# A change to a kernel

A Trainium2 kernel in raw Bass. Each change is traced through the code before it is run; then its result is given, and at the end why.

## The inputs

The reference program's inputs, by name, type and shape:

~~~text
x: float32 [128, 32, 256]
ctx_1024: float32 [128, 257, 256]
L0_xattn_Wq: float32 [256, 256]
L0_xattn_bq: float32 [256]
L0_xattn_Wk: float32 [256, 256]
L0_xattn_bk: float32 [256]
L0_xattn_Wv: float32 [256, 256]
L0_xattn_bv: float32 [256]
L0_attn_Wq: float32 [128, 256]
L0_attn_bq: float32 [128]
L0_attn_Wk: float32 [128, 256]
L0_attn_bk: float32 [128]
L0_attn_Wv: float32 [128, 256]
L0_attn_bv: float32 [128]
L0_attn_Wo: float32 [256, 128]
L0_attn_bo: float32 [256]
L0_ffn_w1: float32 [1024, 256]
L0_ffn_w2: float32 [256, 1024]
L1_xattn_wq: float32 [16, 16, 16]
L1_xattn_bq: float32 [16, 16]
L1_xattn_wk: float32 [16, 16, 16]
L1_xattn_bk: float32 [16, 16]
L1_xattn_wv: float32 [16, 16, 16]
L1_xattn_bv: float32 [16, 16]
L1_xattn_wo: float32 [256, 256]
L1_xattn_bo: float32 [256]
L1_attn_Wq: float32 [256, 256]
L1_attn_bq: float32 [256]
L1_attn_Wk: float32 [256, 256]
L1_attn_bk: float32 [256]
L1_attn_Wv: float32 [256, 256]
L1_attn_bv: float32 [256]
L1_ffn_router_w: float32 [8, 256]
L1_ffn_w1: float32 [8, 256, 1024]
L1_ffn_w2: float32 [8, 1024, 256]
~~~

## The kernel

This version passes the check below. Parts that the changes do not touch are left out, as marked.

~~~python
from contextlib import ExitStack
import numpy as np
import concourse.bass as bass
from concourse import mybir
F32 = mybir.dt.float32
BF16 = mybir.dt.bfloat16
U32 = mybir.dt.uint32
I32 = mybir.dt.int32
ALU = mybir.AluOpType
ACT = mybir.ActivationFunctionType
AX = mybir.AxisListType.X
P = 128
S = 32
NB = P // S
D = 256
H = D // P
KEYS = 257
KT = (KEYS - 1) // P
HD = 128
# ... lines 20 to 22 left out
HG = 2
GD = HG * DH
OWN = RG * DH
# ... lines 26 to 28 left out
EXP = 8
TOPK = 2
# ... lines 31 to 37 stand in the diff
ROWS = ["x0_bv", "a0_bo", "x1_bo", "a1_bv"]
COLS = ["x1_bq", "x1_bv", "a1_bq"]
class Signal:
    def __init__(self, handle, per):
        self.handle, self.per = handle, per
    def at(self, r, k):
        return r * self.per + k
def most_blocks(tokens):
    return (tokens * TOPK + EXP * (P - 1)) // P
def build(nc, t_in, out):
    tiles = t_in["x"].shape[0]
    tokens = tiles * P
    cap = max(1, int(1.25 * tokens / EXP * TOPK))
    blocks = most_blocks(tokens)
# ... lines 52 to 56 left out
    with top:
# ... lines 58 to 65 left out
        const, at = {}, 0
# ... lines 67 to 69 left out
        ident = const["ident"]
        ps = top.enter_context(nc.psum_tensor("ps", [P, 8, 512], F32))
# ... lines 72 to 78 left out
        logits = rt.logits
# ... lines 80 to 100 left out
        self.handle, self.names = handle, names
    def at(self, tile, name):
        return tile * len(self.names) + self.names.index(name) + 1
# ... lines 104 to 114 left out
def W(eng, s, t, k):
    eng.wait_ge(s.handle, s.at(t, k))
class Routing:
    def __init__(self, sb, sem, tiles):
        self.tiles = tiles
# ... lines 120 to 123 left out
        self.logits = sb("logits", [P, tiles, EXP])
# ... lines 125 to 127 left out
        self.rest, self.shifted, self.key = [sb("rt_" + n, [P, GROUP, EXP]) for n in ("rest", "shifted", "key")]
        self.best, self.top, self.second, self.gate_exp, self.share = [sb("rt_" + n, [P, GROUP]) for n in ("best", "top", "second", "gate_exp", "share")]
        self.where = sb("rt_where", [P, GROUP, TOPK, EXP])
        self.where_f = self.where[:].rearrange("p t k e -> p t (k e)")
        self.held = sb("rt_held", [P, GROUP, TOPK, EXP])
        self.both = sb("rt_both", [P, GROUP, EXP])
# ... lines 134 to 150 left out
def count_on_tensor(nc, pe, r, const, g, b, total):
    mm = nc.tensor.matmul
# ... lines 153 to 162 left out
        i = nc.tensor.matmul(b[0:1, k * P:(k + 1) * P], r.tab[:, k:k + 1], const["ident"][:], start=True, stop=True)
    i.then_inc(r.tab_ps, 1)
class RoutingOnVector:
    def __init__(self, nc, dve, r, const, cap, counts, logits_ok=None):
        self.v_, self.dve, self.r, self.const, self.cap, self.counts, self.logits_ok = nc.vector, dve, r, const, cap, counts, logits_ok
    def clear(self):
        r, v_ = self.r, self.v_
# ... lines 170 to 178 left out
        r, v_, dve = self.r, self.v_, self.dve
# ... lines 180 to 183 left out
        r, v_, dve = self.r, self.v_, self.dve
# ... lines 185 to 187 left out
        r, v_, dve = self.r, self.v_, self.dve
# ... lines 189 to 191 left out
        r, v_, dve = self.r, self.v_, self.dve
# ... lines 193 to 195 left out
        r, v_, dve = self.r, self.v_, self.dve
# ... lines 197 to 199 left out
        r, v_, dve = self.r, self.v_, self.dve
# ... lines 201 to 203 left out
        r, v_, dve = self.r, self.v_, self.dve
# ... lines 205 to 207 left out
        r, v_, dve = self.r, self.v_, self.dve
# ... lines 209 to 211 left out
        r, v_, dve = self.r, self.v_, self.dve
# ... lines 213 to 215 left out
        r, v_, dve = self.r, self.v_, self.dve
# ... lines 217 to 219 left out
        r, v_, dve = self.r, self.v_, self.dve
# ... lines 221 to 223 left out
        r, v_, dve = self.r, self.v_, self.dve
# ... lines 225 to 230 left out
        r, v_, dve = self.r, self.v_, self.dve
# ... lines 232 to 234 left out
        r, v_, dve = self.r, self.v_, self.dve
# ... lines 236 to 238 left out
        r, v_, dve = self.r, self.v_, self.dve
        W(dve, r.routed, g, "share")
        v_.tensor_tensor(r.gate[:, 0:n, 1], r.gate_exp[:, 0:n], r.gate[:, 0:n, 0], ALU.mult).then_inc(r.routed.handle, 1)
    def where(self, g, a, n):
        r, v_, dve = self.r, self.v_, self.dve
        dve.wait_ge(r.where_ps, g + 1)
        b = self.counts(g)
        v_.tensor_copy(r.where_f[:, 0:n, :].rearrange("p t e -> p (t e)"), b[:, 0:n * TOPK * EXP]).then_inc(r.routed.handle, 1)
    def carry(self, g, a, n):
        r, v_, dve = self.r, self.v_, self.dve
# ... lines 249 to 252 left out
        r, v_, dve = self.r, self.v_, self.dve
# ... lines 254 to 256 left out
        r, v_, dve = self.r, self.v_, self.dve
# ... lines 258 to 260 left out
        r, v_, dve = self.r, self.v_, self.dve
# ... lines 262 to 264 left out
        r, v_, dve = self.r, self.v_, self.dve
# ... lines 266 to 268 left out
        r, v_, dve = self.r, self.v_, self.dve
# ... lines 270 to 272 left out
        r, v_, dve = self.r, self.v_, self.dve
# ... lines 274 to 276 left out
        r, v_, dve = self.r, self.v_, self.dve
# ... lines 278 to 280 left out
        r, v_, dve = self.r, self.v_, self.dve
# ... lines 282 to 284 left out
        r, v_, dve = self.r, self.v_, self.dve
# ... lines 286 to 288 left out
        r, v_, dve = self.r, self.v_, self.dve
# ... lines 290 to 292 left out
        r, v_, dve = self.r, self.v_, self.dve
# ... lines 294 to 304 left out
        r, v_, dve = self.r, self.v_, self.dve
# ... lines 306 to 308 left out
    def block_table(self, n, first, over, counts=None):
        r, v_, dve, const = self.r, self.v_, self.dve, self.const
# ... lines 311 to 379 left out
        r, v_, dve = self.r, self.v_, self.dve
# ... lines 381 to 383 left out
def stack_phase(nc, first, t_in, const, logits, ps, constants, consts_loaded, zero, contexts, w2, w2_in, table, table_in, tab_i, places, places_in, rt,
                xnorm, out, tiles, cap, sem, sig, sb, sb_loop):
    ident = const["ident"]
# ... lines 387 to 392 left out
    router = sb("router", [P, H, EXP])
# ... lines 394 to 403 left out
    x1_W = sb("x1_W", [P, H, D])
# ... lines 405 to 412 left out
    def small(part, name, width=1):
        return sb(f"{part}_{name}", [P, width])
    LN_OF = ("cross0", "self0", "ffn_in", "query1", "self1", "router")
# ... lines 416 to 421 left out
    xnT = {n: sb(f"{n}_normT", [P, H, P]) for n in LN_OF if n != "ffn_in"}
    ATT = ("cross0", "self0", "self1")
    qT = {n: sb(f"{n}_qT", [P, H, P]) for n in ("cross0", "self0", "query1")}
# ... lines 425 to 435 stand in the diff
    am, qs, dq = small("ffn", "absmax", 2), small("ffn", "qscale", 2), small("ffn", "dequant", 2)
    xr = small("ffn", "rounded", D)
# ... lines 438 to 440 left out
    xb3, x5, xn5 = [[both[:, q, :] for q in (0, 1)] for both in (xb3_both, x5_both, xn5_both)]
# ... lines 442 to 445 left out
    outT = [outT_both[:, q] for q in (0, 1)]
# ... lines 447 to 449 left out
    scaled = [sb(f"x1_scaled{q}", [P, OWN]) for q in (0, 1)]
# ... lines 451 to 474 left out
    C_IN, C_FIRST = (2 * NB + 1) * 16, 3 * 16
    x_saved, n_saved = [sem(f"x_saved{q}") for q in (0, 1)], [sem(f"norm_saved{q}") for q in (0, 1)]
# ... lines 477 to 503 stand in the diff
    rstd_s = {n: Steps(sem("pool_rstd_" + n), ["var", "rstd"]) for n in LN_OF}
    bias_s = {n: Steps(sem("pool_bias_" + n), ["x_bias"]) for n in ("cross0", "self0", "query1", "self1")}
    blocks_s = Steps(sem("pool_query_blocks"), ["blocks"])
# ... lines 507 to 520 left out
    def tiles_scattered(s, early):
        for g, (first, n) in enumerate(GROUPS[:IN_FIRST]):
# ... lines 523 to 525 left out
            for i, (turn, first_unit) in enumerate(places):
                if s == first + n + ROUTED_BEHIND + 4 + turn and early == first_unit:
# ... lines 528 to 537 stand in the diff
        if 0 <= t < tiles:
            W(eng, s, t, k)
    def W_bank(eng, *before):
        for t, *readers in before:
            if 0 <= t < tiles:
                for s, k in readers:
                    W(eng, s, t, k)
                return
    def unit_before(t, u, d):
# ... lines 547 to 553 stand in the diff
        name = step.__name__
        left = CLOSING.get(name, int(name in ("unit_own", "unit_scaled", "unit_turned") and unit[0] >= 2))
        if 0 <= t < tiles - left:
            step(t, *unit)
    SLOTS = range(-AHEAD, tiles + BEHIND)
    def tensor_steps(pe):
        mm = nc.tensor.matmul
        tr = nc.tensor.transpose
        def product(out, pairs):
            for n, (a, b) in enumerate(pairs):
                t = mm(out, a, b, start=n == 0, stop=n == len(pairs) - 1)
            return t
        def product_in_halves(out, pairs):
            for h in range(H):
                t = product(out[:, h * P:(h + 1) * P], [(a, b[:, h * P:(h + 1) * P]) for a, b in pairs])
            return t
        def route_counts(t):
# ... lines 571 to 573 left out
                count_on_tensor(nc, pe, rt, const, g, bank(B["rw"]), g == IN_FIRST - 1)
            if t == TABLE_AT:
                W_bank(pe, (t + 4, (act_s["cross0"], "probs")), (t - 1, (dve_s["self1"], "x5")), (t - 2, (dve_s["self1"], "x5")))
                table_rows_on_tensor(nc, pe, rt, const, 0, bank(B["rw"]))
        def W_counts(t):
            g = group_at(t, 2)
            if g is not None:
                W(pe, routed, g, "where")
            if t == TABLE_AT:
# ... lines 583 to 589 stand in the diff
            W_bank(pe, (t + 3, (dve_s["self0"], "x")), (t - 3, (dve_s["router"], "logits")))
            for h in range(H):
                i = tr(bank(B["s1_norm_T"])[:, h * P:(h + 1) * P], xn["self1"][:, h * P:(h + 1) * P], ident[:])
            i.then_inc(pe_s["self1"].handle, 1)
        def s1_q(t):
# ... lines 595 to 598 left out
        def s1_v_scores(t):
            W(pe, dve_s["self1"], t, "q")
# ... lines 601 to 612 stand in the diff
            W_bank(pe, (t + 3, (o1_ok, 2)), (t + 2, (o1_ok, 3)), (t - 1, (act_s["router"], "normT")))
            for h in range(H):
                i = tr(bank(B["ro_norm_T"])[:, h * P:(h + 1) * P], xn5[t % 2][:, h * P:(h + 1) * P], ident[:])
# ... lines 616 to 624 stand in the diff
            v_.bn_stats(st6[part][:], src).then_inc(mom_s[part].handle, 1)
# ... lines 626 to 628 left out
        def normalise(part, t, src, dst):
            W(dve, rstd_s[part], t, "rstd")
            v_.tensor_scalar(dst, src, mv[part][:, 0:1], rstd[part][:], ALU.subtract, ALU.mult).then_inc(norm_s[part].handle, 1)
        def masked_max(part, t, src, scale, mask):
            v_.scalar_tensor_tensor(masked[part][:], src, scale, mask[:], ALU.mult, ALU.add).then_inc(dve_s[part].handle, 1)
            W(dve, dve_s[part], t, "masked")
            v_.tensor_reduce(nmax[part][:], masked[part][:], AX, ALU.max, negate=True).then_inc(dve_s[part].handle, 1)
        def inverse_sum(part, t):
            W(dve, act_s[part], t, "probs")
            v_.reciprocal(rinv[part][:], rsum[part][:]).then_inc(dve_s[part].handle, 1)
        def unit_own(t, u):
            q = u % 2
            before = unit_before(t, u, 2)
# ... lines 642 to 645 left out
        def unit_turned(t, u):
            W(dve, n1_ok, t, u + 1)
            v_.transpose(outT[t % 2][:, :, u * S:(u + 1) * S], scaled[u % 2][:].rearrange("p (j c) -> p j c", j=H)).then_inc(f1_ok.handle, 1)
        def s1_x(t):
            W(dve, pe_s["self1"], t, "out")
            W(dve, bias_s["query1"], t, "x_bias")
            v_.tensor_tensor(x4[:], bank(B["s1_out"])[:, 0:D], xb3[t % 2][:], ALU.add).then_inc(dve_s["self1_in"].handle, 1)
        def s1_moments(t):
            W(dve, dve_s["self1_in"], t, "x")
            moments("self1", t, x4[:])
        def s1_norm(t):
            normalise("self1", t, x4[:], xn["self1"][:])
        def s1_qT(t):
            W(dve, pe_s["self1"], t, "q")
# ... lines 660 to 666 stand in the diff
            q = t % 2
            W(dve, pe_s["self1"], t, "values")
# ... lines 669 to 671 left out
            v_.scalar_tensor_tensor(x5[q][:], bank(B["s1_values"])[:, 0:D], rinv["self1"][:], xb["self1"][:], ALU.mult, ALU.add).then_inc(dve_s["self1"].handle, 1)
        def ro_moments(t):
            W(dve, dve_s["self1"], t, "x5")
            moments("router", t, x5[t % 2][:])
        def ro_norm(t):
            dve.wait_ge(n_saved[t % 2], (t - t % 2) * 8 + 16)
            normalise("router", t, x5[t % 2][:], xn5[t % 2][:])
# ... lines 679 to 685 stand in the diff
            W(act, pe_s["self1"], t, "normT")
            A(xnT["self1"][:], halves(bank(B["s1_norm_T"])), ACT.Copy).then_inc(act_s["self1"].handle, 1)
        def s1_v(t):
            W(act, pe_s["self1"], t, "v_scores")
            A(val["self1"][:], bank(B["s1_v_scores"])[:, 0:D], ACT.Copy).then_inc(act_s["self1"].handle, 1)
# ... lines 691 to 703 stand in the diff
            W(pool, mom_s[part], t, "moments")
# ... lines 705 to 717 left out
        def unit_scaled(t, u):
            q = u % 2
            before = unit_before(t, u, 2)
# ... lines 721 to 742 left out
    with nc.Block() as block:
# ... lines 744 to 819 left out
        def _(pe):
            mm = nc.tensor.matmul
            tr = nc.tensor.transpose
# ... lines 823 to 838 left out
            def setup_scales():
                pe.wait_ge(su_q, 3)
                mm(ps[:, 2, 2 * D - 2:2 * D], const["ones"][:], fw_abs[:], start=True, stop=True).then_inc(su_mm, 1)
            def setup_folds():
# ... lines 843 to 853 left out
                for h in range(H):
                    for k in range(H):
                        mm(ps[:, 0, 8 + h:9 + h], setup_w["a1_Wk_T"][:, k, h * P:(h + 1) * P], cols["a1_bq"][:, k:k + 1], start=k == 0, stop=k == H - 1)
                pe.wait_ge(su_cp, 1)
# ... lines 858 to 864 stand in the diff
                for h in range(H):
# ... lines 866 to 874 left out
            def c0_scores(t):
# ... lines 876 to 888 left out
            def c0_probs_T(t):
# ... lines 890 to 911 left out
            def c0_out(t):
# ... lines 913 to 915 left out
                product_in_halves(bank(B["c0_out"])[:, 0:D], [(attT["cross0"][:, k, :], full["x0_Wv"][:, k, :]) for k in range(H)]).then_inc(pe_s["cross0"].handle, 1)
# ... lines 917 to 924 left out
            def s0_qkv(t):
# ... lines 926 to 929 left out
                for n, w in enumerate(("a0_Wq_T", "a0_Wk_T")):
                    product(b[:, n * P:(n + 1) * P], [(a0_qkv[w][:, k, :], xnT["self0"][:, k, :]) for k in range(H)])
# ... lines 932 to 944 stand in the diff
                mm(bank(B["s0_out"])[:, 0:D], attT["self0"][:, 0, :], a0_woT[:], start=True, stop=True).then_inc(pe_s["self0"].handle, 1)
# ... lines 946 to 953 left out
            def ff_up0(t):
# ... lines 955 to 958 left out
                product(bank(B["ff_up0"]), [(xqT[:, k, :], fw[0][:, k, 0:FF // 2]) for k in range(H)]).then_inc(pe_s["ffn"].handle, 1)
            def ff_up1(t):
                product(bank(B["ff_up1"]), [(xqT[:, k, :], fw[0][:, k, FF // 2:FF]) for k in range(H)]).then_inc(pe_s["ffn"].handle, 1)
            def ff_hidden_T(t):
# ... lines 963 to 968 left out
            def ff_down(t):
# ... lines 970 to 1020 left out
            def slot(s):
# ... lines 1022 to 1024 left out
                at(s + 2, s0_scores)
                at(s, unit_scores, 2)
# ... lines 1027 to 1033 stand in the diff
                at(s + 2, s0_values)
                at(s, unit_probs_T, 2, 1)
# ... lines 1036 to 1057 left out
                at(s + 3, s0_norm_T)
# ... lines 1059 to 1068 stand in the diff
        @block.scalar
        def _(act):
            A = nc.scalar.activation
# ... lines 1072 to 1080 left out
            def c0_norm_T(t):
                W(act, pe_s["cross0"], t, "normT")
                A(xnT["cross0"][:], halves(bank(B["c0_norm_T"])), ACT.Copy).then_inc(act_s["cross0"].handle, 1)
# ... lines 1084 to 1088 left out
            def c0_probs(t):
                W(act, dve_s["cross0"], t, "max")
                A(prob["cross0"][:], bank(B["c0_scores"])[:, 0:KEYS], ACT.Exp, bias=nmax["cross0"][:], accum_out=rsum["cross0"][:]).then_inc(act_s["cross0"].handle, 1)
            def c0_probs_T(t):
                W(act, pe_s["cross0"], t, "probsT")
                A(probT["cross0"][:], halves(bank(B["c0_probs_T"])), ACT.Copy).then_inc(act_s["cross0"].handle, 1)
            def c0_att_T(t):
                W(act, pe_s["cross0"], t, "attT")
                A(attT["cross0"][:], halves(bank(B["c0_att_T"])), ACT.Copy).then_inc(act_s["cross0"].handle, 1)
            def s0_norm_T(t):
                W(act, pe_s["self0"], t, "normT")
                A(xnT["self0"][:], halves(bank(B["s0_norm_T"])), ACT.Copy).then_inc(act_s["self0"].handle, 1)
            def s0_qkv(t):
# ... lines 1102 to 1107 left out
                A(val["self0"][:, 0:HD], b[:, 2 * P:3 * P], ACT.Copy).then_inc(act_s["self0"].handle, 1)
# ... lines 1109 to 1117 stand in the diff
            def ff_in_T(t):
                W(act, pe_s["ffn_in"], t, "inT")
                A(xqT[:].rearrange("p h t -> p (h t)"), bank(B["ff_in_T"]).bitcast(BF16)[:, 0:H * P], ACT.Copy).then_inc(act_s["ffn_in"].handle, 1)
            def ff_gelu0(t):
                W(act, pe_s["ffn"], t, "up0")
                W(act, dve_s["ffn_in"], t, "dequant")
                A(hid[:, 0:FF // 2], bank(B["ff_up0"]), ACT.Gelu, scale=dq[:, 0:1]).then_inc(act_s["ffn"].handle, 1)
            def ff_gelu1(t):
                W(act, pe_s["ffn"], t, "up1")
                A(hid[:, FF // 2:FF], bank(B["ff_up1"]), ACT.Gelu, scale=dq[:, 0:1]).then_inc(act_s["ffn"].handle, 1)
            def ff_hidden_T(t):
                W(act, pe_s["ffn"], t, "hiddenT")
                A(hqT[:].rearrange("p k t -> p (k t)"), bank(B["ff_hidden_T"]).bitcast(BF16), ACT.Copy).then_inc(act_s["ffn"].handle, 1)
            def q1_norm_T(t):
                W(act, pe_s["query1"], t, "normT")
                A(xnT["query1"][:], halves(bank(B["q1_norm_T"])), ACT.Copy).then_inc(act_s["query1"].handle, 1)
# ... lines 1134 to 1140 left out
            def unit_probs(t, u, r):
# ... lines 1142 to 1146 left out
                A(p1[u % 2][:, r, :], ps[:, r, 0:KEYS], ACT.Exp, bias=nmax1[u % 2][:, r:r + 1], accum_out=rsum1[u % 2][:, r:r + 1]).then_inc(e1_ok.handle, 1)
# ... lines 1148 to 1154 stand in the diff
            def route_exp(s):
# ... lines 1156 to 1158 left out
            def slot(s):
                at(s - 1, unit_probs, 2, 0)
# ... lines 1161 to 1167 stand in the diff
                at(s + 2, c0_probs_T)
# ... lines 1169 to 1191 left out
                at(s + 2, s0_norm_T)
# ... lines 1193 to 1199 stand in the diff
                at(s, unit_probs, 1, 3)
# ... lines 1201 to 1306 left out
        def _(dve):
# ... lines 1308 to 1341 left out
            def setup_folds():
# ... lines 1343 to 1345 left out
                v_.tensor_copy(x1_W[:], ps[:, 3, :].rearrange("p (j d) -> p j d", j=2)).then_inc(su_cp, 1)
# ... lines 1347 to 1349 left out
                v_.tensor_tensor(rows["x1_bo"][:], ps[:, 1, 0:D], rows["x1_bo"][:], ALU.add).then_inc(su_cp, 1)
# ... lines 1351 to 1357 stand in the diff
                moments("cross0", t, xin[m][:])
# ... lines 1359 to 1362 left out
            def c0_max(t):
                W(dve, pe_s["cross0"], t, "scores")
                v_.tensor_reduce(nmax["cross0"][:], bank(B["c0_scores"])[:, 0:KEYS], AX, ALU.max, negate=True).then_inc(dve_s["cross0"].handle, 1)
# ... lines 1366 to 1369 left out
            def c0_att(t):
                W(dve, pe_s["cross0"], t, "values")
                v_.scalar_tensor_tensor(att[:], lastq[t % RING][:], prob["cross0"][:, KEYS - 1:KEYS], bank(B["c0_values"])[:, 0:D], ALU.mult, ALU.add).then_inc(dve_s["cross0"].handle, 1)
                if t == 0:
                    setup_rounded()
            def c0_x(t):
# ... lines 1376 to 1378 left out
                v_.scalar_tensor_tensor(x1[t % 2][:], bank(B["c0_out"])[:, 0:D], rinv["cross0"][:], xb["cross0"][:], ALU.mult, ALU.add).then_inc(dve_s["cross0"].handle, 1)
# ... lines 1380 to 1384 left out
            def s0_norm(t):
                normalise("self0", t, x1[t % 2][:], xn["self0"][:])
                if t == 0:
# ... lines 1388 to 1398 stand in the diff
                W(dve, pe_s["self0"], t, "out")
# ... lines 1400 to 1404 left out
            def row_scale(part, t, n, src):
# ... lines 1406 to 1408 left out
                v_.tensor_scalar(am[:, c], am[:, c], EPS, 1.0 / 127.0, ALU.max, ALU.mult).then_inc(d.handle, 1)
                W(dve, d, t, "clip")
                v_.reciprocal(qs[:, c], am[:, c]).then_inc(d.handle, 1)
                v_.tensor_scalar(dq[:, c], am[:, c], fw_scale[:, c], None, ALU.mult).then_inc(d.handle, 1)
# ... lines 1413 to 1435 left out
                v_.scalar_tensor_tensor(x3[:], bank(B["ff_down"])[:, 0:D], dq[:, 1:2], x2[t % 2][:], ALU.mult, ALU.add).then_inc(dve_s["ffn"].handle, 1)
# ... lines 1437 to 1445 left out
            def unit_inverse(t, u):
                before = unit_before(t, u, 2)
# ... lines 1448 to 1475 left out
            def slot(s):
# ... lines 1477 to 1512 left out
                    first_from(1)
# ... lines 1514 to 1519 stand in the diff
                routing(s - 1, 6)
# ... lines 1521 to 1539 left out
def expert_phase(nc, first, closing, t_in, const, ps, xnorm, table, table_in, places, places_in, tab_i, rt, w2, w2_in, out, tiles, blocks, cap, sem, sig, sb):
    ident = const["ident"]
# ... lines 1542 to 1556 left out
    LATE = tiles - IN_FIRST * GROUP
    first_n = whole_blocks(IN_FIRST * GROUP)
    STARTED = 3
    EARLY = LATE + STARTED + 1
    one = (EARLY, EARLY + (first_n - 3 - EARLY) // 2 * 2)
# ... lines 1562 to 1564 left out
    sync_steps, tensor_steps, scalar_steps, gpsimd_steps, vector_steps = closing
# ... lines 1566 to 1580 left out
    def is_at(u, *at):
        return isinstance(u, int) and u in at
    def reaches(u, ahead):
        return not isinstance(u, int) or u + ahead < blocks
    with nc.Block() as block:
        @block.vector
        def _(dve):
# ... lines 1588 to 1594 stand in the diff
                if is_at(u, 0, first_n):
# ... lines 1596 to 1601 left out
            def down_copy(u, b, n=None):
# ... lines 1603 to 1607 left out
                v_.tensor_scalar(ye[b][:], ps[:, 3, 0:D], gate_of[b][:], None, ALU.mult).then_inc(ye_ok.handle, 1)
# ... lines 1609 to 1649 left out
            unit_turned(tiles - 1, 2)
# ... lines 1651 to 1656 stand in the diff
            s1_x(tiles - 1)
# ... lines 1658 to 1663 left out
            s1_qT(tiles - 1)
# ... lines 1665 to 1670 stand in the diff
            ro_moments(tiles - 1)
# ... lines 1672 to 1684 left out
            down_copy(blocks - 1, (blocks - 1) % 2)
# ... lines 1686 to 1692 stand in the diff
                    t = nc.tensor.transpose(ps[:, 2, h * P:(h + 1) * P], xe[b][:, h * P:(h + 1) * P], ident[:])
# ... lines 1694 to 1726 left out
            def block_products(u, b, n=None):
# ... lines 1728 to 1736 left out
                if is_at(u, 12):
                    table_rows_on_tensor(nc, pe, rt, const, 1, late_counts)
# ... lines 1739 to 1745 stand in the diff
            up(0, 5, 7)
# ... lines 1747 to 1751 left out
            s1_q(tiles - 1)
# ... lines 1753 to 1759 stand in the diff
            ro_norm_T(tiles - 2)
# ... lines 1761 to 1771 left out
            down(blocks - 1, 0, FK)
# ... lines 1773 to 1779 stand in the diff
            def block_gelu(u, b, n=None):
                for half in range(2):
                    gelu(u, b, half)
                if is_at(u, 4, 7):
                    W(act, rt.routed, LAST - (u == 4), "second")
# ... lines 1785 to 1791 stand in the diff
            gelu(0, 0, 1)
# ... lines 1793 to 1799 stand in the diff
            ro_norm_T(tiles - 1)
# ... lines 1801 to 1804 left out
        def _(pool):
# ... lines 1806 to 1882 left out
            pool.wait_ge(ye_out[blocks % 2], (blocks - blocks % 2) * 8)
# ... lines 1884 to 1886 left out
        def _(sp):
            save_x, save_norm, load_w2, saved = sync_steps(sp)
            def up_weights(u, b, n=None):
                if not is_at(u, 1):
                    W(sp, up_ps, u - 2, 2)
                if is_at(u, first_n):
# ... lines 1893 to 1899 stand in the diff
            up_weights(1, 1)
# ... lines 1901 to 1912 left out
            for b in (0, 1):
                sp.wait_ge(ye_out[b], (blocks + 1 - b) // 2 * 16)
def shape_constants(np, tiles, blocks):
    f = np.float32
    p = np.arange(P)
# ... lines 1918 to 1925 stand in the diff
    c["rev8"] = np.broadcast_to((EXP - np.arange(EXP)).astype(f), (P, EXP))
# ... lines 1927 to 1939 left out
    B = a["x"].shape[0]
    tiles = B // NB
# ... lines 1942 to 1989 left out
~~~

## The check

Each version is built for the chip and then run in the instruction-level simulator with its race detector on. The run must end, and the outputs must be finite and agree with the reference within bounds. A version can fail by a data race, a semaphore race, a deadlock, NaN or inf, wrong values, a read of memory that it has not written, or a refusal by the build. The simulator fills memory that was never written with NaN and refuses most reads of bytes that still belong to an earlier tile.

## Change 1, to the kernel above

~~~diff
--- before.py
+++ after.py
@@ -31,7 +31,7 @@
 EPS = 1e-5
 MAGIC = 1.5 * 2.0 ** 23
 MASKED = -1e30
-WIDTH = {"ident": P, "causal": P, "band": P, "head_of_dim": HG, "before": P,
+WIDTH = {"ident": P, "causal": S, "band": S, "blocks": P, "head_of_dim": HG, "before": P,
          "ones": P, "rev8": EXP, "row": 1, "eids": EXP, "column_of": EXP}
 FULL = ["x0_Wv", "a1_Wv"]
 SETUP = ["x0_Wq_T", "x0_Wk_T", "x1_woT", "a1_Wq_T", "a1_Wk_T"]
@@ -425,11 +425,13 @@
     kT = sb("self0_kT", [P, H, P])
     q1T = sb("self1_qT", [P, H, P])
     val = {n: small(n, "val", D) for n in ATT[1:]}
-    masked = {n: small(n, "masked", P) for n in ATT[1:]}
+    masked = {n: small(n, "masked", S) for n in ATT[1:]}
+    spread = small("self0", "prob_spread", P)
+    turned = small("self1", "prob_turned", S)
     nmax = {n: small(n, "nmax") for n in ATT}
     rsum = {n: small(n, "rsum") for n in ATT}
     rinv = {n: small(n, "rinv") for n in ATT}
-    prob = {n: small(n, "prob", KEYS if n == "cross0" else P) for n in ATT}
+    prob = {n: small(n, "prob", KEYS if n == "cross0" else S) for n in ATT}
     probT = {n: sb(f"{n}_probT", [P, KT if n == "cross0" else 1, P]) for n in ATT}
     att = small("cross0", "att", D)
     attT = {n: sb(f"{n}_attT", [P, H, P]) for n in ATT[:2]}
@@ -477,27 +479,27 @@
     QUANT = ["absmax", "clip", "qscale", "dequant", "rounded", "quant"]
     pe_s = {n: Steps(sem("tensor_" + n), v) for n, v in {
         "cross0": ["normT", "q", "scores", "probsT", "values", "attT", "out"],
-        "self0": ["normT", "qkv", "scores", "probsT", "values", "out"],
+        "self0": ["normT", "qkv", "scores", "values", "out"],
         "ffn_in": ["inT"],
         "ffn": ["up0", "up1", "hiddenT", "down"],
         "query1": ["normT", "q"],
-        "self1": ["out", "normT", "q", "v_scores", "probsT", "values"],
+        "self1": ["out", "normT", "q", "v_scores", "values"],
         "router": ["normT", "logits"]}.items()}
     act_s = {n: Steps(sem("scalar_" + n), v) for n, v in {
         "cross0": ["normT", "q", "probs", "probsT", "attT"],
-        "self0": ["normT", "qkv", "probs", "probsT", "attT"],
+        "self0": ["normT", "qkv", "probs", "attT"],
         "ffn_in": ["inT"],
         "ffn": ["gelu0", "gelu1", "hiddenT"],
         "query1": ["normT", "q"],
-        "self1": ["normT", "v", "probs", "probsT"],
+        "self1": ["normT", "v", "probs"],
         "router": ["normT"]}.items()}
     dve_s = {n: Steps(sem("vector_" + n), v) for n, v in {
         "cross0": ["max", "inv", "att", "x"],
-        "self0": ["masked", "max", "inv", "scaled", "x"],
+        "self0": ["masked", "max", "inv", "scaled", "probsT", "x"],
         "ffn_in": QUANT,
         "ffn": QUANT + ["x"],
         "self1_in": ["x"],
-        "self1": ["q", "masked", "max", "inv", "x5"],
+        "self1": ["q", "masked", "max", "turned", "probsT", "inv", "x5"],
         "router": ["logits"]}.items()}
     mom_s = {n: Steps(sem("vector_moments_" + n), ["stats", "moments"]) for n in LN_OF}
     norm_s = {n: Steps(sem("vector_norm_" + n), ["norm"]) for n in LN_OF}
@@ -528,10 +530,10 @@
                     yield first + i
     def bank(n):
         return ps[:, n, :]
-    B = {"ff_hidden_T": 6, "ro_logits": 4, "s0_scores": 5, "c0_scores": 7, "V0": 5, "ff_down": 6, "s0_probs_T": 4, "rw": 7, "c0_probs_T": 5, "s0_values":
+    B = {"ff_hidden_T": 6, "ro_logits": 4, "s0_scores": 5, "c0_scores": 7, "V0": 5, "ff_down": 6, "rw": 7, "c0_probs_T": 5, "s0_values":
          4, "s0_out": 4, "q1_norm_T": 7, "c0_values": 5, "V1": 6, "q1_q": 7, "s1_norm_T": 4, "c0_att_T": 5, "ro_norm_T": 6, "c0_out": 5, "ff_in_T": 7,
          "s1_q": 4, "ff_up0": 6, "ff_up1": 7, "V2": 6, "V3": 5, "s1_v_scores": 7, "c0_norm_T": 6, "s0_norm_T": 5, "c0_q": 6,
-         "s1_probs_T": 4, "s0_qkv": 5, "s1_values": 7, "s1_out": 4}
+         "s0_qkv": 5, "s1_values": 7, "s1_out": 4}
     def W(eng, s, r, k):
         eng.wait_ge(s.handle, s.at(r, k))
     def W_if(eng, t, s, k):
@@ -547,7 +549,7 @@
         return (t, u - d) if u >= d else (t - 1, u - d + NB)
     def halves(ap):
         return ap[:, 0:H * P].rearrange("p (h t) -> p h t", h=H)
-    CLOSING = {"s1_v_scores": 2, "s1_probs_T": 2, "s1_values": 2, "s1_out": 1, "s1_norm_T": 1, "ro_norm_T": 3, "s1_q": 1, "s1_qT": 2, "s1_masked": 2, "s1_inv": 2, "ro_norm": 3, "s1_x5": 2,
+    CLOSING = {"s1_v_scores": 2, "s1_values": 2, "s1_out": 1, "s1_norm_T": 1, "ro_norm_T": 3, "s1_q": 1, "s1_qT": 2, "s1_masked": 2, "s1_turned": 2, "s1_inv": 2, "ro_norm": 3, "s1_x5": 2,
                "s1_x": 1, "s1_moments": 1, "ro_moments": 2, "s1_norm": 1, "s1_v": 2, "s1_probs": 2, "s1_bias": 2, "ro_rstd": 3, "s1_rstd": 1, "ro_logits": 4,
                "save_norm": 3, "save_x": 2}
     def at(t, step, *unit):
@@ -583,7 +585,6 @@
                 pe.wait_ge(rt.tab_ok, 2)
         def s1_out(t):
             W(pe, f1_ok, t, NB)
-            W_bank(pe, (t - 1, (act_s["self1"], "probsT")))
             product_in_halves(bank(B["s1_out"])[:, 0:D], [(outT[t % 2][:, k, :], x1_W[:, k, :]) for k in range(H)]).then_inc(pe_s["self1"].handle, 1)
         def s1_norm_T(t):
             W(pe, norm_s["self1"], t, "norm")
@@ -601,12 +602,12 @@
             W_counts(t)
             W_bank(pe, (t + 3, (act_s["ffn"], "gelu1")), (t + 2, (act_s["query1"], "q")), (t - 1, (dve_s["self1"], "x5")))
             product(bank(B["s1_v_scores"])[:, 0:D], [(xnT["self1"][:, k, :], full["a1_Wv"][:, k, :]) for k in range(H)])
-            product(bank(B["s1_v_scores"])[:, D:D + P], [(q1T[:, k, :], xnT["self1"][:, k, :]) for k in range(H)]).then_inc(pe_s["self1"].handle, 1)
-        def s1_probs_T(t):
-            W(pe, act_s["self1"], t, "probs")
-            tr(bank(B["s1_probs_T"])[:, 0:P], prob["self1"][:], ident[:]).then_inc(pe_s["self1"].handle, 1)
+            for k in range(H):
+                for b in range(NB):
+                    i = mm(bank(B["s1_v_scores"])[b * S:(b + 1) * S, D:D + S], q1T[:, k, b * S:(b + 1) * S], xnT["self1"][:, k, b * S:(b + 1) * S], start=k == 0, stop=k == H - 1)
+            i.then_inc(pe_s["self1"].handle, 1)
         def s1_values(t):
-            W(pe, act_s["self1"], t, "probsT")
+            W(pe, dve_s["self1"], t, "probsT")
             mm(bank(B["s1_values"])[:, 0:D], probT["self1"][:, 0, :], val["self1"][:], start=True, stop=True).then_inc(pe_s["self1"].handle, 1)
         def ro_norm_T(t):
             W(pe, norm_s["router"], t, "norm")
@@ -616,9 +617,9 @@
             i.then_inc(pe_s["router"].handle, 1)
         def ro_logits(t):
             W(pe, act_s["router"], t, "normT")
-            W_bank(pe, (t + 3, (dve_s["self1_in"], "x")), (t + 2, (act_s["self1"], "probsT")), (t - 1, (dve_s["router"], "logits")))
+            W_bank(pe, (t + 3, (dve_s["self1_in"], "x")), (t + 2, (dve_s["self1"], "q")), (t - 1, (dve_s["router"], "logits")))
             product(bank(B["ro_logits"])[:, 0:EXP], [(xnT["router"][:, k, :], router[:, k, :]) for k in range(H)]).then_inc(pe_s["router"].handle, 1)
-        return product, product_in_halves, route_counts, W_counts, s1_out, s1_norm_T, s1_q, s1_v_scores, s1_probs_T, s1_values, ro_norm_T, ro_logits
+        return product, product_in_halves, route_counts, W_counts, s1_out, s1_norm_T, s1_q, s1_v_scores, s1_values, ro_norm_T, ro_logits
     def vector_steps(dve):
         v_ = nc.vector
         def moments(part, t, src):
@@ -660,7 +661,14 @@
             v_.tensor_tensor(q1T[:], halves(bank(B["s1_q"])), a1_c[:].unsqueeze(2).broadcast_to([P, H, P]), ALU.add).then_inc(dve_s["self1"].handle, 1)
         def s1_masked(t):
             W(dve, act_s["self1"], t, "v")
-            masked_max("self1", t, bank(B["s1_v_scores"])[:, D:D + P], float(D) ** -0.5, const["band"])
+            masked_max("self1", t, bank(B["s1_v_scores"])[:, D:D + S], float(D) ** -0.5, const["band"])
+        def in_blocks(ap):
+            return ap.rearrange("p (b k) -> p b k", b=NB)
+        def s1_turned(t):
+            W(dve, act_s["self1"], t, "probs")
+            v_.transpose(turned[:], prob["self1"][:]).then_inc(dve_s["self1"].handle, 1)
+            W(dve, dve_s["self1"], t, "turned")
+            v_.tensor_tensor(in_blocks(probT["self1"][:, 0, :]), turned[:].unsqueeze(1).broadcast_to([P, NB, S]), in_blocks(const["blocks"]), ALU.mult).then_inc(dve_s["self1"].handle, 1)
         def s1_inv(t):
             inverse_sum("self1", t)
         def s1_x5(t):
@@ -679,7 +687,7 @@
         def ro_logits(t):
             W(dve, pe_s["router"], t, "logits")
             v_.tensor_copy(logits[:, t, :], bank(B["ro_logits"])[:, 0:EXP]).then_inc(dve_s["router"].handle, 1)
-        return moments, normalise, masked_max, inverse_sum, unit_own, unit_turned, s1_x, s1_moments, s1_norm, s1_qT, s1_masked, s1_inv, s1_x5, ro_moments, ro_norm, ro_logits
+        return moments, normalise, masked_max, inverse_sum, unit_own, unit_turned, s1_x, s1_moments, s1_norm, s1_qT, s1_masked, in_blocks, s1_turned, s1_inv, s1_x5, ro_moments, ro_norm, ro_logits
     def scalar_steps(act):
         A = nc.scalar.activation
         def s1_norm_T(t):
@@ -691,13 +699,10 @@
         def s1_probs(t):
             W(act, dve_s["self1"], t, "max")
             A(prob["self1"][:], masked["self1"][:], ACT.Exp, bias=nmax["self1"][:], accum_out=rsum["self1"][:]).then_inc(act_s["self1"].handle, 1)
-        def s1_probs_T(t):
-            W(act, pe_s["self1"], t, "probsT")
-            A(probT["self1"][:, 0, :], bank(B["s1_probs_T"])[:, 0:P], ACT.Copy).then_inc(act_s["self1"].handle, 1)
         def ro_norm_T(t):
             W(act, pe_s["router"], t, "normT")
             A(xnT["router"][:], halves(bank(B["ro_norm_T"])), ACT.Copy).then_inc(act_s["router"].handle, 1)
-        return s1_norm_T, s1_v, s1_probs, s1_probs_T, ro_norm_T
+        return s1_norm_T, s1_v, s1_probs, ro_norm_T
     def gpsimd_steps(pool):
         tt = nc.gpsimd.tensor_tensor
         def inverse_std(part, t):
@@ -858,7 +863,7 @@
                 for k in range(H):
                     t = mm(ps[:, 1, 0:D], bv_rep[:, k, :], setup_w["x1_woT"][:, k, :], start=k == 0, stop=k == H - 1)
                 t.then_inc(su_mm, 1)
-            product, product_in_halves, route_counts, W_counts, s1_out, s1_norm_T, s1_q, s1_v_scores, s1_probs_T, s1_values, ro_norm_T, ro_logits = tensor_steps(pe)
+            product, product_in_halves, route_counts, W_counts, s1_out, s1_norm_T, s1_q, s1_v_scores, s1_values, ro_norm_T, ro_logits = tensor_steps(pe)
             def c0_norm_T(t):
                 W(pe, norm_s["cross0"], t, "norm")
                 W_bank(pe, (t - 4, (o1_ok, 3)), (t - 2, (act_s["ffn"], "gelu0")), (t - 1, (act_s["cross0"], "q")))
@@ -932,13 +937,12 @@
                 product(b[:, 2 * P:3 * P], [(xnT["self0"][:, k, :], a0_qkv["a0_Wv_T"][:, k, :]) for k in range(H)]).then_inc(pe_s["self0"].handle, 1)
             def s0_scores(t):
                 W(pe, act_s["self0"], t, "qkv")
-                mm(bank(B["s0_scores"])[:, 0:P], qT["self0"][:, 0, :], kT[:, 0, :], start=True, stop=True).then_inc(pe_s["self0"].handle, 1)
-            def s0_probs_T(t):
-                W(pe, dve_s["self0"], t, "scaled")
+                for b in range(NB):
+                    i = mm(bank(B["s0_scores"])[b * S:(b + 1) * S, 0:S], qT["self0"][:, 0, b * S:(b + 1) * S], kT[:, 0, b * S:(b + 1) * S], start=True, stop=True)
+                i.then_inc(pe_s["self0"].handle, 1)
+            def s0_values(t):
+                W(pe, dve_s["self0"], t, "probsT")
                 W_bank(pe, (t - 6, (dve_s["router"], "logits")), (t - 3, (dve_s["self1_in"], "x")), (t - 1, (dve_s["self0"], "x")))
-                tr(bank(B["s0_probs_T"])[:, 0:P], prob["self0"][:], ident[:]).then_inc(pe_s["self0"].handle, 1)
-            def s0_values(t):
-                W(pe, act_s["self0"], t, "probsT")
                 mm(bank(B["s0_values"])[:, 0:P], val["self0"][:, 0:HD], probT["self0"][:, 0, :], start=True, stop=True).then_inc(pe_s["self0"].handle, 1)
             def s0_out(t):
                 W(pe, act_s["self0"], t, "attT")
@@ -1027,7 +1031,6 @@
                 at(s + 3, c0_scores)
                 at(s, unit_values, 0)
                 at(s + 1, ff_down)
-                at(s + 2, s0_probs_T)
                 at(s, unit_probs_T, 2, 0)
                 route_counts(s - 1)
                 at(s + 3, c0_probs_T)
@@ -1059,10 +1062,9 @@
                 at(s + 1, unit_probs_T, 0, 1)
                 at(s + 4, c0_q)
                 at(s + 1, unit_scores, 1)
-                at(s - 1, s1_probs_T)
                 at(s + 3, s0_qkv)
+                at(s, s1_out)
                 at(s - 1, s1_values)
-                at(s, s1_out)
                 at(s + 1, unit_probs_T, 1, 0)
             for s in SLOTS:
                 slot(s)
@@ -1109,9 +1111,6 @@
             def s0_probs(t):
                 W(act, dve_s["self0"], t, "max")
                 A(prob["self0"][:], masked["self0"][:], ACT.Exp, bias=nmax["self0"][:], accum_out=rsum["self0"][:]).then_inc(act_s["self0"].handle, 1)
-            def s0_probs_T(t):
-                W(act, pe_s["self0"], t, "probsT")
-                A(probT["self0"][:, 0, :], bank(B["s0_probs_T"])[:, 0:P], ACT.Copy).then_inc(act_s["self0"].handle, 1)
             def s0_values(t):
                 W(act, pe_s["self0"], t, "values")
                 A(attT["self0"][:, 0, :], bank(B["s0_values"])[:, 0:P], ACT.Identity, bias=a0_col["a0_bv"][:]).then_inc(act_s["self0"].handle, 1)
@@ -1148,7 +1147,7 @@
             def unit_probs_T(t, u, j):
                 W(act, t1_ps, t, 2 * u + j + 1)
                 A(p1T[u % 2][:, 2 * j:2 * j + 2].rearrange("p r k t -> p r (k t)"), ps[:, 2 * j:2 * j + 2, 0:KT * P], ACT.Copy).then_inc(t1_ok.handle, 1)
-            s1_norm_T, s1_v, s1_probs, s1_probs_T, ro_norm_T = scalar_steps(act)
+            s1_norm_T, s1_v, s1_probs, ro_norm_T = scalar_steps(act)
             def second_exp(g):
                 W(act, routed, g, "second")
                 A(rt.gate_exp[:], rt.second[:], ACT.Exp).then_inc(rt.exp_ok, 1)
@@ -1161,7 +1160,6 @@
                 at(s - 1, unit_probs, 2, 1)
                 at(s - 1, unit_probs, 2, 2)
                 at(s + 2, c0_probs)
-                at(s + 1, s0_probs_T)
                 at(s - 1, unit_probs, 2, 3)
                 at(s - 1, unit_probs_T, 2, 0)
                 at(s + 1, s0_values)
@@ -1193,7 +1191,6 @@
                 at(s - 2, s1_probs)
                 route_exp(s - 2)
                 at(s + 3, c0_q)
-                at(s - 2, s1_probs_T)
                 at(s, unit_probs, 1, 0)
                 at(s, unit_probs, 1, 1)
                 at(s, unit_probs, 1, 2)
@@ -1351,7 +1348,7 @@
             for q in (0, 1):
                 dve.sem_inc(x_saved[q], 16)
                 dve.sem_inc(n_saved[q], 16)
-            moments, normalise, masked_max, inverse_sum, unit_own, unit_turned, s1_x, s1_moments, s1_norm, s1_qT, s1_masked, s1_inv, s1_x5, ro_moments, ro_norm, ro_logits = vector_steps(dve)
+            moments, normalise, masked_max, inverse_sum, unit_own, unit_turned, s1_x, s1_moments, s1_norm, s1_qT, s1_masked, in_blocks, s1_turned, s1_inv, s1_x5, ro_moments, ro_norm, ro_logits = vector_steps(dve)
             def c0_moments(t):
                 m = t % RING
                 dve.wait_ge(x_in[m], (t - m) * (32 // RING) + 32)
@@ -1388,11 +1385,13 @@
                     setup_clipped()
             def s0_masked(t):
                 W(dve, pe_s["self0"], t, "scores")
-                masked_max("self0", t, bank(B["s0_scores"])[:, 0:P], float(HD) ** -0.5, const["causal"])
+                masked_max("self0", t, bank(B["s0_scores"])[:, 0:S], float(HD) ** -0.5, const["causal"])
             def s0_scaled(t):
                 inverse_sum("self0", t)
                 W(dve, dve_s["self0"], t, "inv")
-                v_.tensor_scalar(prob["self0"][:], prob["self0"][:], rinv["self0"][:], None, ALU.mult).then_inc(dve_s["self0"].handle, 1)
+                v_.scalar_tensor_tensor(in_blocks(spread[:]), prob["self0"][:].unsqueeze(1).broadcast_to([P, NB, S]), rinv["self0"][:], in_blocks(const["blocks"]), ALU.mult, ALU.mult).then_inc(dve_s["self0"].handle, 1)
+                W(dve, dve_s["self0"], t, "scaled")
+                v_.transpose(probT["self0"][:, 0, :], spread[:]).then_inc(dve_s["self0"].handle, 1)
                 if t == 0:
                     setup_folds()
             def s0_x(t):
@@ -1514,6 +1513,7 @@
                 at(s + 2, ff_quantise_hidden)
                 at(s + 1, unit_max, 1, 0)
                 at(s, unit_turned, 3)
+                at(s - 1, s1_turned)
                 routing(s - 1, 5)
                 at(s + 1, unit_max, 1, 1)
                 at(s - 1, s1_inv)
@@ -1588,7 +1588,7 @@
             v_ = nc.vector
             rv = RoutingOnVector(nc, dve, rt, const, cap, lambda g: late_counts)
             second_table = rv.block_table(1, first_n, tiles)
-            moments, normalise, masked_max, inverse_sum, unit_own, unit_turned, s1_x, s1_moments, s1_norm, s1_qT, s1_masked, s1_inv, s1_x5, ro_moments, ro_norm, ro_logits = vector_steps(dve)
+            moments, normalise, masked_max, inverse_sum, unit_own, unit_turned, s1_x, s1_moments, s1_norm, s1_qT, s1_masked, in_blocks, s1_turned, s1_inv, s1_x5, ro_moments, ro_norm, ro_logits = vector_steps(dve)
             def column(u, n):
                 return dve.value_load(tab_i[round_of(u, n)][0:1, bass.ds(u + P, 1)], min_val=0, max_val=EXP * tiles)
             def stage_from(u, b, n=None):
@@ -1651,6 +1651,7 @@
             s1_masked(tiles - 2)
             unit_turned(tiles - 1, 3)
             stage_from(2, 0)
+            s1_turned(tiles - 2)
             s1_inv(tiles - 2)
             ro_norm(tiles - 3)
             s1_x5(tiles - 2)
@@ -1665,6 +1666,7 @@
             stage_gates(0, 0)
             stage_gates(1, 1)
             s1_masked(tiles - 1)
+            s1_turned(tiles - 1)
             s1_inv(tiles - 1)
             ro_norm(tiles - 2)
             s1_x5(tiles - 1)
@@ -1686,7 +1688,7 @@
         @block.tensor
         def _(pe):
             mm = nc.tensor.matmul
-            product, product_in_halves, route_counts, W_counts, s1_out, s1_norm_T, s1_q, s1_v_scores, s1_probs_T, s1_values, ro_norm_T, ro_logits = tensor_steps(pe)
+            product, product_in_halves, route_counts, W_counts, s1_out, s1_norm_T, s1_q, s1_v_scores, s1_values, ro_norm_T, ro_logits = tensor_steps(pe)
             def rows_T(u, b):
                 pe.wait_ge(xe_in[b], (u - b) * 8 + 16)
                 for h in range(H):
@@ -1739,7 +1741,6 @@
             rows_T(0, 0)
             s1_v_scores(tiles - 2)
             up(0, 0, 4)
-            s1_probs_T(tiles - 2)
             up(0, 4, 5)
             s1_values(tiles - 2)
             s1_out(tiles - 1)
@@ -1753,7 +1754,6 @@
             up(1, 0, 3)
             s1_v_scores(tiles - 1)
             up(1, 3, 7)
-            s1_probs_T(tiles - 1)
             up(1, 7, 8)
             s1_values(tiles - 1)
             ro_logits(tiles - 3)
@@ -1773,7 +1773,7 @@
         @block.scalar
         def _(act):
             A = nc.scalar.activation
-            s1_norm_T, s1_v, s1_probs, s1_probs_T, ro_norm_T = scalar_steps(act)
+            s1_norm_T, s1_v, s1_probs, ro_norm_T = scalar_steps(act)
             def gelu(u, b, half):
                 W(act, up_ps, u, half + 1)
                 A(heT[b][:, half * FK // 2:(half + 1) * FK // 2, :].rearrange("p k t -> p (k t)"), ps[:, half, :], ACT.Gelu).then_inc(heT_ok.handle, 1)
@@ -1785,7 +1785,6 @@
                     A(rt.gate_exp[:], rt.second[:], ACT.Exp).then_inc(rt.exp_ok, 1)
             s1_v(tiles - 2)
             s1_probs(tiles - 2)
-            s1_probs_T(tiles - 2)
             gelu(0, 0, 0)
             s1_norm_T(tiles - 1)
             ro_norm_T(tiles - 3)
@@ -1793,7 +1792,6 @@
             A(exp_table[:], const["row"][:], ACT.Exp, scale=0.0)
             s1_v(tiles - 1)
             s1_probs(tiles - 1)
-            s1_probs_T(tiles - 1)
             ro_norm_T(tiles - 2)
             gelu(1, 1, 0)
             gelu(1, 1, 1)
@@ -1893,7 +1891,7 @@
                     sp.wait_ge(rt.tab_ok, 4)
                 e = sp.value_load(tab_i[round_of(u, n)][0:1, bass.ds(u, 1)], min_val=0, max_val=EXP - 1)
                 sp.dma_start(w1[b][:], t_in["m_w1"][e]).then_inc(w1_in[b], 16)
-                if is_at(u, EARLY - 1):
+                if is_at(u, one[1]):
                     saved()
                     sp.wait_ge(table_in, TOPK * tiles * 16)
                     sp.dma_start(places[1][:], table.rearrange("(p c) w -> p c w", c=ROW)[:, 0:EXP * tiles + 1, :]).then_inc(places_in[1], 16)
@@ -1918,8 +1916,10 @@
     same = p[:, None] // S == p[None, :] // S
     c = {}
     c["ident"] = np.eye(P, dtype=f)
-    c["causal"] = np.where(same & (p[None, :] <= p[:, None]), 0.0, MASKED).astype(f)
-    c["band"] = np.where(same & (abs(p[None, :] - p[:, None]) <= 2), 0.0, MASKED).astype(f)
+    key, query = np.arange(S)[None, :], p[:, None] % S
+    c["causal"] = np.where(key <= query, 0.0, MASKED).astype(f)
+    c["band"] = np.where(abs(key - query) <= 2, 0.0, MASKED).astype(f)
+    c["blocks"] = same.astype(f)
     c["head_of_dim"] = ((p % GD // DH)[:, None] == np.arange(HG)[None, :]).astype(f) * f(DH ** -0.5)
     c["before"] = (p[:, None] < p[None, :]).astype(f)
     c["ones"] = np.ones((P, P), f)
~~~

### Trace

1. Hunks in order.
- `WIDTH`: `causal` and `band` become 32 wide; `blocks` (128) is new.
- `masked` and `prob` of self0/self1 become [128,32]; `spread` [128,128] and `turned` [128,32] are new.
- Steps: "probsT" leaves `pe_s` and `act_s` and joins `dve_s`; self1 gains "turned".
- `B` drops `s0_probs_T` and `s1_probs_T`, and `CLOSING` drops `s1_probs_T`; "s1_turned": 2 is added.
- `s1_out` loses its `W_bank` (bank 4).
- `s1_v_scores`: 8 quadrant matmuls into bank 7; `s1_values` waits on DVE.
- `ro_logits`: a bank-4 reader is renamed to `(dve_s["self1"], "q")`.
- `s1_masked` narrows; `s1_turned` is new; the ACT copies go.
- `s0_scores`: 4 quadrant matmuls into bank 5; `s0_values` takes the `W_bank`.
- PE slot: `s1_out` moves ahead of `s1_values`.
- `s0_scaled` writes `spread`, then transposes it.
- Closing phase: the same calls are added or removed.
- SP: the `places[1]` load moves from `EARLY - 1` to `one[1]`.
- Host constants.

2. Counts. `dve_s["self1"]` lists 7 names. DVE issues q (`s1_qT`), masked, max, turned, probsT, inv, x5. `s1_turned` stands before `s1_inv` in the slot and in both closing tiles. `dve_s["self0"]`: masked, max, inv, scaled, probsT, x gives 6 increments. `pe_s["self1"]` for tile t: out in slot t, normT, q, v_scores, values at the end of slot t+1. With the new order, `s1_out(s)` increments before `s1_values(s - 1)`. `Steps.at` is `tile * len(self.names) + self.names.index(name) + 1`, a single count per semaphore. Does the count still mean the named step?

3. Hand run, 5 names. Tile 0: out=1, normT=2, q=3, v_scores=4, values=5. Tile 1: out=6. `CLOSING` leaves 2 tiles for `s1_v_scores` and 1 for `s1_q`. The closing PE order is `s1_v_scores(tiles - 2)`, `s1_values(tiles - 2)`, `s1_out(tiles - 1)`, so v_scores(t) falls in slot t+1, before values(t). Slot 0 end: out(0) brings the count to 1. Slot 1: normT(0), q(0), v_scores(0) bring it to 4. Then `at(s, s1_out)` issues out(1), which brings it to 5, and `at(s - 1, s1_values)` issues values(0), which brings it to 6. The two meanings are swapped: value 5t+5, read as "values" of tile t, is produced by out(t+1). Value 5t+6, read as "out" of tile t+1, is produced by values(t). The passing code issued values then out, which matched the numbering.

4. Consumers. `s1_x5(t)`: `W(dve, pe_s["self1"], t, "values")` then reads `bank(B["s1_values"])`, bank 7. That wait is now met by out(t+1), a bank-4 matmul issued before the values matmul. What else orders the bank-7 read behind `s1_values(t)`? DVE order: `at(s, unit_turned, 3)`, `at(s - 1, s1_turned)`, routing, `unit_max`, `s1_inv(s - 1)`, and later x5. out(s) needs `f1_ok` NB from `unit_turned(s, 3)`; values(s-1) needs probsT from `s1_turned(s - 1)`. The position of `s1_x(s)`, whose wait 5s+1 is now met by values(s-1), decides the matter. If `s1_x(s)` precedes `s1_x5(s - 1)`, the read is covered. The slot lines 1521 to 1539 are left out. The closing phase prints `s1_inv(tiles - 2)`, `ro_norm(tiles - 3)`, `s1_x5(tiles - 2)`, then `s1_x(tiles - 1)`, but there PE keeps values before out, so that order is right for it. Whether the loop's DVE order was x5 then x in the passing code is not printed. The x buffers give a hint: `x5 = values*rinv + xb["self1"]`, and `s1_x(s)` overwrites `x4`. The passing PE order of values then out, mirrored by the closing order, suggests x5(s-1) before x(s). The diff does not touch those DVE lines.

5. With x5(s-1) first, first trip s=1: DVE waits for count 5, which out(1) supplies. It then reads bank 7 columns 0:256 while PE's `s1_values(0)` writes them. Matmuls complete in program order, per the Trainium skill, "TensorE: Matmul & The Clock Gate". That only places values after out, so nothing DVE has observed covers it. Lines 669 to 671, further waits of `s1_x5`, are left out. The only PE signal for values(t) is this semaphore. The following PE step, `unit_probs_T(s+1, 1, 0)`, signals `t1_ps` to ACT; a transitive cover would need DVE to wait on that chain before x5. `unit_max(s+1, 1, 1)` depends on scores issued before. This leaves a read of bank 7 unordered against a PE write, a bank conflict that the Trainium skill, "PSUM — Partial Sum Buffer", lists as a collision. The bytes were written earlier by v_scores, so they are not unwritten.

6. Removed wait in `s1_out`. Bank 4's previous user is now `s1_q(s - 1)`, read by `s1_qT(s - 1)`. PE's `s1_v_scores(s - 1)` waits `W(pe, dve_s["self1"], t, "q")` earlier in the slot, which closes it. In the closing phase `s1_v_scores(tiles - 2)` precedes `s1_out(tiles - 1)` likewise.

7. `ro_logits(t)`: `W_bank` takes the first valid tile. In the closing phase, t=tiles-3 gives t+3 invalid and t+2=tiles-1, whose q read is the last bank-4 reader before it. The reader is named correctly.

8. Quadrant matmuls. k=0 carries `start` for b=0..3 on partitions 32b..32b+31; k=1 accumulates. The start clears bits per bank and quadrant only, so the groups are independent. The value columns 0:256 were finished before, and their data stays. All tiles are column tiles with K=128, starting at 0/32/64/96. `s0_scores` has the same shape with single matmuls.

9. Arithmetic. self1: `turned[32b+j, i] = prob[32b+i, j]` by the 32×32 block transpose. Broadcast over 4 blocks times `blocks` gives the block-diagonal probT. self0: `spread` is block-diagonal, and a per-block transpose of [128,128] transposes each diagonal block in place. Masks use `p % S`, matching the narrowed scores. Same-engine reads wait on "turned" and "scaled". Operands are in SBUF from partition 0.

10. Reuse. `probT["self1"]` rewritten at t+1 follows x5(t) and x(t+1) on DVE, and the latter's wait now covers values(t). `prob["self1"]` is overwritten by ACT at t+1 after max(t+1), which DVE issues after its wait on "turned"(t). `spread` at t+1 follows `s0_x(t)`, which waited on out, which follows probsT. `s0_values` keeps the bank-4 waits. These close.

11. The `places[1]` load moves later, to u=`one[1]`. Its consumers and whether `is_at` sees that integer are in left-out lines; a deadlock there cannot be shown.

12. Weighing. The printed fault is the swapped numbering of `pe_s["self1"]`, met at tile 0 in slot 1, well before the expert phase. It exposes the bank-7 read in `s1_x5` unless `s1_x` precedes it in the unprinted DVE slot. All increments come from one engine in order, so a data race is expected rather than a semaphore race. The forecast is a data race on bank 7.

Verdict before the run: it fails with a data race (chance of passing: 30 in 100).

### Result

The version failed with a data race.

~~~text
PsumBankConflict: PSUM bank conflict (core 0): DVE READ(ps) and the earlier PE WRITE(ps) both use PSUM bank 7, partitions 0-31, and nothing orders them: the earlier instruction is PE instruction #795 and engine DVE is only synchronized with PE instructions through #794.
Prior Instruction I-1668 :  PE Matmult wait:S[vector_self1]>=5 out=[dt.float32@ps_set+3584:[[4096, 128], [1, 256]]] in=[dt.float32@self1_val_set:[[256, 128], [1, 256]], dt.float32@self1_probT_set:[[128, 128], [1, 128]]] start_tensor_calc=True stop_tensor_calc=True tile_size=(128, 128) tile_position=(0, 0)  update:S[tensor_self1]++1
Current Instruction I-17792 : DVE TensorScalarPtr wait:S[x_saved0]>=16 out=[dt.float32@x5_set:[[512, 128], [1, 256]]] in=[dt.float32@ps_set+3584:[[4096, 128], [1, 256]], dt.float32@self1_rinv_set:[[1, 128], [1, 1]], dt.float32@self1_x_bias_set:[[256, 128], [1, 256]]] op0=AluOpType.mult reverse0=False op1=AluOpType.add reverse1=False apply_transpose=False is_tensor_scalar_addr=False is_scalar_tensor_tensor=True is_tensor_tensor_scan=False negate_second_output=False  update:S[vector_self1]++1
~~~

## Trying a fix

Steps 3 to 5 found it. PE #795 is `s1_values(0)` (its wait is `vector_self1` >= 5, "probsT"); DVE instruction I-17792 is `s1_x5`, synchronized only through #794. The repair must restore values before out in the slot, as `Steps` numbers them and the closing phase issues them.

~~~diff
--- before.py
+++ after.py
@@ -1064,6 +1064,6 @@
                 at(s + 1, unit_scores, 1)
                 at(s + 3, s0_qkv)
+                at(s - 1, s1_values)
                 at(s, s1_out)
-                at(s - 1, s1_values)
                 at(s + 1, unit_probs_T, 1, 0)
             for s in SLOTS:
~~~

Count 5 of tile 0 is again made by `s1_values(0)`, so `s1_x5` waits for its own matmul. No deadlock is expected: `s1_turned(s - 1)` follows `unit_turned(s, 3)` on DVE and cannot need `s1_out(s)`. Bank 4 stays covered by the "q" wait in `s1_v_scores`. The main remaining risk is the load of `places[1]` moved to `one[1]`, whose consumers are left out and which the first fault could have hidden. Chance of passing: 77 in 100.

The patched version passed the check.

The run confirms that the restored order passes in the simulator (it was not run on a chip). It cures the fault and gives up only the reordering in one hunk, whose removal of `s1_probs_T` stays: `s1_out(s)` queues behind `s1_values(s - 1)` and its "probsT" wait. "The repair must restore" is too strong: "out" on a semaphore of its own, with its waits moved there, should do as well. "Again" is false of count 5, which was "probsT" in the passing kernel. The `places[1]` move was not tested alone.

## Why change 1 failed

`Steps.at` turns a name into one count, so a semaphore's increments must come in the order of its list; this rule comes from the code. Before the change, values then out kept it.

A chip could be harmed, depending on timing (not run): the Trainium skill, "PSUM — Partial Sum Buffer", states that two engines on one bank and quadrant at once raise a collision error and can read wrong data; an early read would take `v`.

The trace in hindsight. Step 3 decided it, and its recount holds. Step 4 guessed, from the closing phase, that `s1_x5(s - 1)` precedes `s1_x(s)` in the left-out DVE slot; the message bears this out. Step 5 rested on the left-out waits of `s1_x5`; the message prints one, on `x_saved0`, and none covered the values matmul. Step 11 left the moved `places[1]` load open; the patched version keeps that move, as it keeps the removed `W_bank` of step 6 and the quadrant matmuls of step 8.

To carry over. When a change reorders two steps in an engine's slot that increment the same counted semaphore, even for different tiles, recount which instruction produces each value that a wait names, for tile 0 and tile 1.
